# A change to a kernel

A Trainium2 kernel in raw Bass. Each change is traced through the code before it is run; then its result is given, and at the end why.

## The inputs

From the reference program:

~~~python
kernel_name = 'mk_conv_seq_d2_conv_nchw512_r2_9a7dbc'
~~~

The reference program's inputs, by name, type and shape:

~~~text
x: float32 [8, 256, 32, 32]
L0_conv_gamma: float32 [1, 256, 1, 1]
L0_conv_w_qkv: float32 [768, 256]
L0_conv_w_out: float32 [256, 256]
L0_conv_cpb_w0: float32 [64, 2]
L0_conv_cpb_b0: float32 [64]
L0_conv_cpb_w1: float32 [64, 64]
L0_conv_cpb_b1: float32 [64]
L0_conv_cpb_w2: float32 [8, 64]
L0_conv_cpb_b2: float32 [8]
L1_conv_Wf: float32 [32, 256]
L1_conv_bf: float32 [32]
L1_conv_Wg: float32 [32, 256]
L1_conv_bg: float32 [32]
L1_conv_Wh: float32 [256, 256]
L1_conv_bh: float32 [256]
L1_conv_gamma: float32 [1]
~~~

## The kernel

This version passes the check below. Parts that the changes do not touch are left out, as marked.

~~~python
from contextlib import ExitStack
import numpy as np
import concourse.bass as bass
from concourse import mybir
ALU = mybir.AluOpType
ACT = mybir.ActivationFunctionType
AX_X = mybir.AxisListType.X
F32 = mybir.dt.float32
F32R = mybir.dt.float32r
P = 128
HD = 32
HG = P // HD
EPS = 1e-5
LEAK = 0.1
BIG = 3.0e38
BIASED = 3
HP = HG // 2
P_SLOTS = 5
PV_LAG = 2
def two_layer_attention(nc, x, gamma, w_qkv, w_out, w0, b0, w1, b1, w2, b2,
                        Wf, bf, Wg, bg, Wh, bh, gamma1, rel_log, ident_in, out):
    B, C, H, W = x.shape
    N = H * W
    KC = C // P
    NT = N // P
    HALF = 512
    NHALF = N // HALF
    G = C // P
    ROWS = P // W
    DY, DX = 2 * H - 1, 2 * W - 1
    NA = H + (NT - 1) * ROWS
    D0 = w0.shape[0]
    SCALE = HD ** -0.5
    C8 = Wf.shape[0]
    KS = 3 * HD
    TG = NHALF * NT
    x_dram = x.rearrange("b (k p) h w -> b p k (h w)", p=P)
    out_dram = out.rearrange("b (k p) h w -> b p k (h w)", p=P)
    table_dram = nc.dram_tensor("bias_table", [G * HG, DY * DX], F32)
    q_dram = nc.dram_tensor("q_parts", [2, HG, HD, N], F32)
    k_dram = nc.dram_tensor("k_parts", [2, HG, HD, N], F32)
    lines_dram = nc.dram_tensor("bias_lines", [W, G * HG, DY, W], F32)
    with ExitStack() as ctx:
        def sb(name, shape, dt=F32):
            return ctx.enter_context(nc.sbuf_tensor(name, shape, dt))
        def sem(name):
            return ctx.enter_context(nc.semaphore(name))
        psum = ctx.enter_context(nc.psum_tensor("psum", [P, 8, HALF], F32))
        def pair(bank):
            return psum[:, bank:bank + 2, :].rearrange("p a b -> p (a b)")
        ident = sb("ident", [P, P])
        mean_w = sb("mean_w", [P, P])
        eps_col = sb("eps_col", [P, 1])
        wqkvT = sb("wqkvT", [P, KC, 3 * C])
        woutT = sb("woutT", [P, G, C])
        whT = sb("whT", [P, KC, C])
        wfgT = sb("wfgT", [P, KC, 2, KS])
        bfg = sb("bfg", [KS, 2])
        bh_all = sb("bh_all", [P, C])
        gamma_col = sb("gamma_col", [P, KC])
        gamma1_col = sb("gamma1_col", [P, 1])
        bias_lines = sb("bias_lines_sb", [P, G * HG, NA * W])
        xn = sb("xn", [P, KC, N])
        st = sb("st", [P, 2, N], F32R)
        q_stack = sb("q_stack", [KS + 2, G, NHALF, HG, HALF], F32R)
        KMAIN = 3 * N // 4
        k_main = sb("k_main", [KS + 2, HG, KMAIN], F32R)
        k_tail = sb("k_tail", [KS + 2, G, HG, N - KMAIN], F32R)
        vT = sb("vT", [P, NT, C])
        nmax = sb("nmax", [P, HG * NT])
        rowsum = sb("rowsum", [P, HG * NT])
        lnsum = sb("lnsum", [P, HG * NT])
        invsum = sb("invsum", [P, HG * NT])
        shift = sb("shift", [P, HG * NT])
        shift_hi = sb("shift_hi", [P, HG * NT], F32R)
        shift_parts = sb("shift_parts", [P, NHALF, 2, HG * NT // NHALF])
        shift_rows = sb("shift_rows", [HG * NT, NHALF, P], F32R)
        biased = sb("biased", [P, BIASED, N])
        probs = sb("probs", [P, P_SLOTS, 2, HALF])
        o = sb("o", [P, G, N])
        x1 = sb("x1", [P, KC, N])
        fg_stack = sb("fg_stack", [KS, 2, N], F32R)
        nmax1 = sb("nmax1", [P, NT])
        l1 = sb("l1", [P, NT])
        rl1 = sb("rl1", [P, NT])
        squares = st[:].bitcast(F32)
        lnvar = o[:, 1, :]
        rstd = o[:, 1, :]
        attn1 = (probs[:, 0].rearrange("p h n -> p (h n)"), probs[:, 1].rearrange("p h n -> p (h n)"), o[:, 1, :])
        hT = probs[:, 2:4].rearrange("p s h n -> p (s h n)").rearrange("p (t c) -> p t c", c=C)
        HS = 4
        hs = probs[:, 4].rearrange("p h n -> p (h n)").rearrange("p (s c) -> p s c", c=C)
        wraw = probs[:].rearrange("p s h n -> p (s h n)")
        wq_raw = wraw[:, 0:6 * C].rearrange("p (t c) -> p t c", c=C)
        wo_raw = wraw[:, 6 * C:8 * C].rearrange("p (t c) -> p t c", c=C)
        wh_raw = wraw[:, 8 * C:10 * C].rearrange("p (t c) -> p t c", c=C)
        wf_raw = wraw[0:C8, 10 * C:11 * C]
        wg_raw = wraw[0:C8, 11 * C:12 * C]
        mlp = wraw[0:D0, 12 * C:]
        w0T, w1_raw, w1T = mlp[0:2, 0:D0], mlp[:, D0:2 * D0], mlp[:, 2 * D0:3 * D0]
        w2T, w2_raw = mlp[:, 3 * D0:3 * D0 + G * HG], mlp[0:G * HG, 4 * D0:5 * D0]
        b0_col, b1_col = mlp[:, 5 * D0:5 * D0 + 1], mlp[:, 5 * D0 + 1:5 * D0 + 2]
        b2_col = mlp[0:G * HG, 5 * D0 + 2:5 * D0 + 3]
        w0_raw = mlp[:, 6 * D0:6 * D0 + 2]
        room = bias_lines[:].rearrange("p h n -> p (h n)")
        MSTEPS = 9
        MC = DY * DX // MSTEPS
        assert MC * MSTEPS == DY * DX and MC <= HALF
        rel_sb = room[0:2, 0:DY * DX]
        table_sb = room[0:G * HG, DY * DX:2 * DY * DX]
        sum1, sum2, hidden1, hidden2 = (room[0:D0, 2 * DY * DX + 2 * i * MC:2 * DY * DX + 2 * (i + 1) * MC]
                                        .rearrange("p (s n) -> p s n", s=2) for i in range(4))
        weights_loaded = sem("weights_loaded")
        rel_loaded = sem("rel_loaded")
        table_stored = sem("table_stored")
        lines_stored = sem("lines_stored")
        consts_set = sem("consts_set")
        w_turned = sem("w_turned")
        w_kept = sem("w_kept")
        hidden1_mm, hidden1_sum, hidden1_ready = sem("hidden1_mm"), sem("hidden1_sum"), sem("hidden1_ready")
        hidden2_mm, hidden2_sum, hidden2_ready = sem("hidden2_mm"), sem("hidden2_sum"), sem("hidden2_ready")
        table_mm = sem("table_mm")
        table_ready = sem("table_ready")
        credit = {}
        def counted(name, per_batch):
            s = sem(name)
            credit[name] = (s, per_batch)
            return s
        x_loaded = counted("x_loaded", 16)
        res_loaded = counted("res_loaded", 16)
        Q_DMAS = 3 * NHALF * 16
        K_DMAS = 3 * 3 * 16
        q_stored = counted("q_stored", G * 16)
        q_loaded = counted("q_loaded", G * Q_DMAS)
        k_stored = counted("k_stored", G * 16)
        k_loaded = counted("k_loaded", G * K_DMAS)
        rows_loaded = counted("rows_loaded", G * NHALF * 32)
        y_stored = counted("y_stored", 16)
        TENSOR = dict(mean_mm=1, var_mm=1, qk_mm=2 * (NHALF + 1), v_mm=NT, a_mm=G * HG * NT, shift_mm=G * NHALF, s_mm=G * TG * HP,
                      pv_mm=G * TG, proj_mm=KC * NHALF, fg_mm=3, h_mm=NT, s1_mm=NT, sa_mm=NT)
        VECTOR = dict(centered=KC, normed=KC, lo_ready=2 * (NHALF + 1), a_max=G * HG * NT, scaled=G * NHALF,
                      shifted=2 * G * NHALF, split_hi=G * NHALF,
                      parts_ready=G * NHALF, bias_added=G * TG * HP, x1_ready=KC * NHALF, fg_lo=3, h_ready=NT,
                      nmax1_ready=NT, rl1_ready=NT, hs_ready=NT, y_ready=KC * NHALF)
        SCALAR = dict(squared=KC, rstd_ready=2, hi_ready=2 * (NHALF + 1), v_ready=NT, sum_ready=G * HG * NT, ln_ready=2 * G * NHALF,
                      rows_ready=G * NHALF, probs_ready=G * TG * HP, o_ready=G * NHALF, fg_hi=3, e1_ready=NT)
        for kind in (TENSOR, VECTOR, SCALAR):
            for name, n in kind.items():
                counted(name, n)
        lines_loaded = sem("lines_loaded")
        per_batch = {name: k for name, (s, k) in credit.items()}
        SEMS = {name: s for name, (s, k) in credit.items()}
        start = {name: k * (2 if name in ("s_mm", "bias_added", "probs_ready") else 1)
                 for name, k in per_batch.items()}
        def need(eng, name, b, n):
            value = b * per_batch[name] + (start[name] + n)
            if isinstance(value, int):
                if value > 0:
                    eng.wait_ge(SEMS[name], value)
            elif eng is nc.sync:
                need_beside(eng, (lines_stored, 16 * W), (name, b, n))
            else:
                eng.wait_ge(SEMS[name], value)
        def need_beside(eng, constant, *waits):
            values = [(name, b * per_batch[name] + (start[name] + n)) for name, b, n in waits]
            values = [(name, v if isinstance(v, int) else eng.to_reg(v)) for name, v in values]
            eng.wait_ge(*constant)
            for name, v in values:
                eng.wait_ge(SEMS[name], v)
        A_TILES = HG * NT
        HM = A_TILES // NHALF
        QUANTA = 4
        side_0 = [(2 + i, "q", i) for i in range(QUANTA)] + [(5, "high_q", 0), (7, "low_q", 0)]
        side_0 += [(5 + t, "v", t) for t in range(NT)] + [(4 + t, "keep_v", t) for t in range(NT)]
        side_0 += [(10 + i, "k", i) for i in range(QUANTA)] + [(14, "high_k", 0), (16, "low_k", 0)]
        side_0 += [(14 + i, "proj", i) for i in range(KC * NHALF * G)]
        side_0 += [(15 + 2 * j, "add_x", j) for j in range(KC * NHALF)]
        side_0 += [(20 + i, "mean", i) for i in range(QUANTA)] + [(23, "centre", 0), (24, "square", 0)]
        side_0 += [(24 + i, "f", i) for i in range(QUANTA)] + [(27, "high_f", 0), (29, "low_f", 0)]
        side_0 += [(27 + i, "var", i) for i in range(QUANTA)] + [(30, "rstd", 0)]
        side_1 = [(3 + t, "h", t) for t in range(NT)] + [(3 + t, "keep_h", t) for t in range(NT)]
        for t in range(NT):
            at = 6 + 8 * t // 3
            side_1 += [(at, "s1", t), (at, "max1", t), (at, "exp1", t), (at + 2, "scale_h", t)]
            side_1 += [(at + 4 + i, "sa", QUANTA * t + i) for i in range(QUANTA)]
        for side, at in ((side_0, HM), (side_1, HM + 1)):
            side += [(at, "ln", 0), (at + 2, "shift", 0), (at + 4, "turn", 0), (at + 3, "keep_rows", 0)]
        column_0 = [(1, "rstd", 1), (3, "norm", 0), (10, "norm", 1)]
        column_0 += [(5, "shift", 1), (8, "turn", 1), (7, "keep_rows", 1)]
        for kind, half, one, two in (("g", 0, 2, 4), ("g", 1, 8, 10), ("k0", 0, 14, 16), ("k0", 1, 24, 27)):
            column_0 += [(one, kind, 2 * half), (two, kind, 2 * half + 1), (two + 1, "high_" + kind, half),
                         (two + 3, "low_" + kind, half)]
        column_1 = [(i // 2, "add_y", i) for i in range(KC * NHALF)]
        column_1 += [(4, "shift", 1), (7, "turn", 1), (6, "keep_rows", 1)]
        for kind, half, one, two in (("q0", 0, 4, 6), ("q0", 1, 11, 13)):
            column_1 += [(one, kind, 2 * half), (two, kind, 2 * half + 1), (two + 1, "high_" + kind, half),
                         (two + 3, "low_" + kind, half)]
        SIDES = {(0, "rows"): side_0, (0, "columns"): column_0, (1, "rows"): side_1, (1, "columns"): column_1}
        LAYER_1 = ("proj", "add_x", "f", "high_f", "low_f", "g", "high_g", "low_g", "h", "keep_h", "s1", "max1",
                   "exp1", "scale_h", "sa", "add_y")
        AHEAD = ("mean", "centre", "square", "var", "rstd", "norm", "q0", "high_q0", "low_q0", "k0", "high_k0",
                 "low_k0")
        def side_work(g, phase, n, b, first, last):
            for at, kind, arg in SIDES[g, phase]:
                if at != n:
                    continue
                if kind in LAYER_1:
                    if not first:
                        yield kind, arg, b - 1
                elif kind in AHEAD:
                    if not last:
                        yield kind, arg, b + 1
                else:
                    yield kind, arg, b
        SN = TG * HP
        S_SLOTS = 3
        def ring(g, first):
            items = []
            for phase, count in (("rows", A_TILES), ("columns", SN)):
                for n in range(count):
                    items.append((phase, n))
                    for at, kind, arg in SIDES[g, phase]:
                        if at == n and (kind == "turn" or (kind == "s1" and not first)):
                            items.append((kind, arg))
            columns = items.index(("columns", 0))
            assert (len(items) - columns) % S_SLOTS == 0
            banks = [(0, 2)[(n - columns) % 2] for n in range(columns)]
            banks += [(0, 2, 6)[(n - columns) % S_SLOTS] for n in range(columns, len(items))]
            return items, banks
        def bank_of(g, first, item):
            items, banks = ring(g, first)
            return banks[items.index(item)]
        def before_in_bank(g, first, item):
            items, banks = ring(g, first)
            n = items.index(item)
            before = [i for i in range(n) if banks[i] == banks[n]]
            return items[before[-1]] if before else None
        def alone(kinds):
            for schedule in SIDES.values():
                for at, kind, arg in sorted(schedule, key=lambda entry: entry[0]):
                    if kind in kinds:
                        yield kind, arg, B - 1
        def batches(eng, body):
            body(0, first=True, last=False)
            with eng.Fori(1, B - 1) as b:
                body(b, first=False, last=False)
            body(B - 1, first=False, last=True)
        def row_tile(m):
            r, rest = divmod(m, HM)
            h, t = divmod(rest, NT // NHALF)
            return r, h, (NHALF - 1 - r) * (NT // NHALF) + t
        def column_tile(n):
            q, j = divmod(n, HP)
            half, t = divmod(q, NT)
            return half, t, j
        KCHUNKS = (0, N // 2, KMAIN, N)
        LEAD = 3
        def last_in_slot(n):
            return SN - (SN - 1 - n) % BIASED
        def split(g, t, half=NHALF - 1):
            return (1 - t) * NHALF + half + 1 if g == 0 else 2 * NHALF + t + 1
        block = ctx.enter_context(nc.Block())
        @block.sync
        def _(sp):
            for name in ("x_loaded", "res_loaded", "q_stored", "q_loaded", "k_stored", "k_loaded", "rows_loaded",
                         "y_stored"):
                sp.sem_inc(SEMS[name], start[name])
            sp.dma_start(xn[:], x_dram[0]).then_inc(x_loaded, 16)
            n = 0
            for dst, src in (
                (ident[:], ident_in),
                (wq_raw, w_qkv.rearrange("(t p) c -> p t c", p=P)),
                (wo_raw, w_out.rearrange("(t p) c -> p t c", p=P)),
                (wh_raw, Wh.rearrange("(t p) c -> p t c", p=P)),
                (wf_raw, Wf), (wg_raw, Wg),
                (bh_all[:], bh.rearrange("(a c) -> a c", a=1).broadcast_to((P, C))),
                (gamma_col[:, 0:1], gamma[0, 0:P].rearrange("p a b -> p (a b)")),
                (gamma_col[:, 1:2], gamma[0, P:2 * P].rearrange("p a b -> p (a b)")),
                (gamma1_col[:], gamma1.rearrange("(a b) -> a b", a=1).broadcast_to((P, 1))),
                (w0_raw, w0), (w1_raw, w1), (w2_raw, w2),
                (b0_col, b0.rearrange("(a b) -> a b", b=1)),
                (b1_col, b1.rearrange("(a b) -> a b", b=1)),
                (b2_col, b2.rearrange("(a b) -> a b", b=1)),
            ):
                sp.dma_start(dst, src).then_inc(weights_loaded, 16)
                n += 1
            for part in range(KS // HD):
                sp.dma_start(bfg[part * HD:(part + 1) * HD, 0:1],
                             bf.rearrange("(a b) -> a b", b=1)).then_inc(weights_loaded, 16)
                sp.dma_start(bfg[part * HD:(part + 1) * HD, 1:2],
                             bg.rearrange("(a b) -> a b", b=1)).then_inc(weights_loaded, 16)
                n += 2
            assert n == N_WEIGHTS
            sp.dma_start(rel_sb, rel_log).then_inc(rel_loaded, 16)
            def through_dram(dram, store_sem):
                sp.dma_start(dram.ap().rearrange("l h d n -> (h d) l n"), st[:].bitcast(F32)).then_inc(store_sem, 16)
            def q_out(b, g):
                need(sp, "lo_ready", b, split(g, 0))
                need(sp, "q_loaded", b, g * Q_DMAS)
                through_dram(q_dram, q_stored)
            def q_in(b, g, done):
                need(sp, "q_stored", b, 16 * (g + 1))
                need(sp, *done)
                for r, part in enumerate((0, 0, 1)):
                    for half in range(NHALF):
                        sp.dma_start(q_stack[r * HD:(r + 1) * HD, g, half].bitcast(F32),
                                     q_dram.ap()[part, :, :, half * HALF:(half + 1) * HALF]
                                     .rearrange("h d n -> d h n")).then_inc(q_loaded, 16)
            def k_out(b, g):
                need(sp, "lo_ready", b, split(g, 1))
                need(sp, "k_loaded", b, g * K_DMAS)
                through_dram(k_dram, k_stored)
            def k_in(b, g, chunk):
                need(sp, "k_stored", b, 16 * (g + 1))
                cols = slice(KCHUNKS[chunk], KCHUNKS[chunk + 1])
                dst = k_main[:, :, cols] if cols.start < KMAIN else k_tail[:, g]
                for r, part in enumerate((0, 1, 0)):
                    sp.dma_start(dst[r * HD:(r + 1) * HD].bitcast(F32),
                                 k_dram.ap()[part, :, :, cols].rearrange("h d n -> d h n")).then_inc(k_loaded, 16)
            def shift_to_stack(b, g, r):
                need(sp, "rows_ready", b, g * NHALF + r + 1)
                for part in range(2):
                    sp.dma_start(q_stack[KS + part:KS + part + 1, g, NHALF - 1 - r].bitcast(F32)
                                 .rearrange("p h (t n) -> p (h t) n", n=P),
                                 shift_rows[part * HM:(part + 1) * HM, r, :].bitcast(F32)).then_inc(rows_loaded, 16)
            def residual_in(b):
                need(sp, "y_stored", b, 0)
                sp.dma_start(x1[:], x_dram[b]).then_inc(res_loaded, 16)
            def result_out(b):
                need(sp, "y_ready", b, KC * NHALF)
                sp.dma_start(out_dram[b], x1[:]).then_inc(y_stored, 16)
            sp.wait_ge(table_ready, MSTEPS)
            sp.dma_start(table_dram.ap(), table_sb).then_inc(table_stored, 16)
            sp.wait_ge(table_stored, 16)
            for x in range(W):
                src = table_dram.ap().rearrange("h (a w) -> h a w", w=DX)[:, :, W - 1 - x:2 * W - 1 - x]
                sp.dma_start(lines_dram.ap()[x], src).then_inc(lines_stored, 16)
                if x == W // 2:
                    k_out(0, 0)
                elif x == 3 * W // 4:
                    q_out(0, 0)
            for chunk in (2, 0, 1):
                k_in(0, 0, chunk)
            q_in(0, 0, ("s_mm", -1, SN))
            sp.wait_ge(lines_stored, 16 * W)
            for yl in range(ROWS):
                sp.dma_start(bias_lines[yl * W:(yl + 1) * W],
                             lines_dram.ap()[:, :, ROWS - 1 - yl:ROWS - 1 - yl + NA]
                             .rearrange("x h a w -> x h (a w)")).then_inc(lines_loaded, 16)
            def columns_done(b, g, chunk):
                need(sp, "s_mm", b, g * SN + (SN - SN // NHALF) + KCHUNKS[chunk + 1] // P * HP)
            def element(b, first, last):
                q_out(b, 1)
                q_in(b, 1, ("s_mm", b, 0))
                if not last:
                    need(sp, "v_mm", b, NT)
                    need(sp, "qk_mm", b, split(1, 1))
                    sp.dma_start(xn[:], x_dram[b + 1]).then_inc(x_loaded, 16)
                k_out(b, 1)
                k_in(b, 1, 2)
                for r in range(NHALF):
                    shift_to_stack(b, 0, r)
                for chunk in range(2):
                    columns_done(b, 0, chunk)
                    k_in(b, 1, chunk)
                if not last:
                    k_out(b + 1, 0)
                    need(sp, "s_mm", b, SN)
                    k_in(b + 1, 0, 2)
                for r in range(NHALF):
                    shift_to_stack(b, 1, r)
                if not first:
                    result_out(b - 1)
                if not last:
                    q_out(b + 1, 0)
                    q_in(b + 1, 0, ("s_mm", b, SN))
                if not last:
                    for chunk in range(2):
                        columns_done(b, 1, chunk)
                        k_in(b + 1, 0, chunk)
                residual_in(b)
            batches(sp, element)
            result_out(B - 1)
            sp.wait_ge(y_stored, 16 * (B + 1))
        @block.tensor
        def _(pe):
            for name in TENSOR:
                pe.sem_inc(SEMS[name], start[name])
            pe.wait_ge(weights_loaded, 16 * N_WEIGHTS)
            pe.wait_ge(consts_set, 1)
            turned = 0
            for src in tiles_to_turn((wq_raw, wo_raw, wh_raw), (wf_raw, wg_raw), (w0_raw, w1_raw, w2_raw)):
                rows, cols = src.shape
                if turned >= 8:
                    pe.wait_ge(w_kept, turned - 7)
                pe.transpose(psum[0:cols, turned % 8, 0:rows], src, ident[0:rows, 0:rows]).then_inc(w_turned, 1)
                turned += 1
            pe.wait_ge(w_kept, turned)
            def product(quantum, bank, lhsT, src, done, rows=P):
                half, k = divmod(quantum, KC)
                mm = pe.matmul(psum[0:rows, bank + half, :], lhsT(k), src[:, k, half * HALF:(half + 1) * HALF],
                               start=(k == 0), stop=(k == KC - 1))
                if quantum == NHALF * KC - 1:
                    mm.then_inc(SEMS[done], 1)
            def do(kind, arg, b, g, first, last, tail=False):
                if kind == "mean":
                    if arg == 0:
                        need(pe, "x_loaded", b, 16)
                        need(pe, "lo_ready", b - 1, split(1, 1))
                    product(arg, 6, lambda k: mean_w[:], xn, "mean_mm")
                elif kind == "var":
                    if arg == 0:
                        need(pe, "squared", b, KC)
                    product(arg, 6, lambda k: mean_w[:], squares, "var_mm")
                elif kind in ("q", "k"):
                    t = ("q", "k").index(kind)
                    if arg == 0:
                        need(pe, "normed", b, KC)
                        if t == 0:
                            need(pe, "bias_added", b, 0)
                        else:
                            need(pe, "lo_ready", b, split(1, 0))
                    product(arg, 6, lambda k: wqkvT[:, k, t * C + P:t * C + 2 * P], xn, "qk_mm")
                elif kind in ("q0", "k0"):
                    t = ("q0", "k0").index(kind)
                    half, k = divmod(arg, KC)
                    bank = 5 - t * half
                    if k == 0:
                        need(pe, "normed", b, KC)
                        if t == 0 and half:
                            need(pe, "lo_ready", b, split(0, 0, 0))
                        elif t == 0:
                            need(pe, "lo_ready", b, split(0, 1, 0))
                            need(pe, "y_ready", b - 2, KC * NHALF)
                            need(pe, "o_ready", b - 1, NHALF)
                        elif half:
                            need(pe, "o_ready", b - 1, 1)
                        else:
                            need(pe, "fg_lo", b - 2, 3)
                            need(pe, "v_ready", b - 1, NT)
                    mm = pe.matmul(psum[:, bank, :], wqkvT[:, k, t * C:t * C + P],
                                   xn[:, k, half * HALF:(half + 1) * HALF], start=(k == 0), stop=(k == KC - 1))
                    if k == KC - 1:
                        mm.then_inc(SEMS["qk_mm"], 1)
                elif kind == "v":
                    if arg == 0:
                        need(pe, "o_ready", b, 0)
                    elif arg >= 2:
                        need(pe, "v_ready", b, arg - 1)
                    for k in range(KC):
                        mm = pe.matmul(psum[:, 4 + arg % 2, 0:C], xn[:, k, arg * P:(arg + 1) * P],
                                       wqkvT[:, k, 2 * C:3 * C], start=(k == 0), stop=(k == KC - 1))
                    mm.then_inc(SEMS["v_mm"], 1)
                elif kind == "proj":
                    j, gg = divmod(arg, G)
                    c, half = divmod(j, NHALF)
                    if arg == 0:
                        need(pe, "o_ready", b, G * NHALF)
                        if not tail:
# ... lines 460 to 520 left out
            def free_bank(item, b, g, first, last):
                before = before_in_bank(g, first, item)
                if before is not None:
                    kind, n = before
                    if kind == "rows":
                        need(pe, "a_max", b, g * A_TILES + n + 1)
                    elif kind == "s1":
                        need(pe, "nmax1_ready", b - 1, n + 1)
# ... lines 529 to 544 left out
            def beside(g, phase, n, b, first, last):
                for kind, arg, e in side_work(g, phase, n, b, first, last):
                    if kind == "turn":
                        bank = free_bank((kind, arg), b, g, first, last)
                        need(pe, "parts_ready", b, g * NHALF + arg + 1)
                        pe.matmul(psum[0:2 * HM, bank, 0:P], shift_parts[:, arg].rearrange("p l m -> p (l m)"),
                                  ident[:], start=True, stop=True).then_inc(SEMS["shift_mm"], 1)
                    else:
                        do(kind, arg, e, g, first, last)
            def row_tiles(b, g, first, m):
# ... lines 555 to 564 left out
                pe.matmul(psum[:, bank + 1, :], lhsT, back(main, HALF - keys, HALF, KMAIN), start=True,
                          stop=True).then_inc(SEMS["a_mm"], 1)
            def rows_phase(b, g, first, last):
                for m in range(A_TILES):
                    if m >= LEAD:
                        row_tiles(b, g, first, m)
                    beside(g, "rows", m, b, first, last)
            def key_tile(g, h, t):
                if t * P < KMAIN:
                    return k_main[:, h, t * P:(t + 1) * P]
                return k_tail[:, g, h, t * P - KMAIN:(t + 1) * P - KMAIN]
# ... lines 576 to 647 left out
            def element(b, first, last):
                for g in range(G):
                    rows_phase(b, g, first, last)
                    columns_phase(b, g, first, last)
# ... lines 652 to 655 left out
        def _(act):
# ... lines 657 to 659 left out
            def do(kind, arg, b, g, first, last, tail=False):
# ... lines 661 to 704 left out
                elif kind == "ln":
                    u = g * NHALF + arg
                    cols = slice(arg * HM, (arg + 1) * HM)
                    need(act, "sum_ready", b, g * A_TILES + (arg + 1) * HM)
                    need(act, "shifted", b, 2 * u - 2)
                    nc.scalar.activation(lnsum[:, cols], rowsum[:, cols], ACT.Ln).then_inc(SEMS["ln_ready"], 1)
# ... lines 711 to 724 left out
            def output(b, g, half, last):
                if g == 0:
                    need(act, "proj_mm", b - 1, KC * NHALF)
                else:
                    need(act, "sa_mm", b - 1, NT)
                    if not last:
                        need(act, "normed", b + 1, KC)
                need(act, "pv_mm", b, g * TG + (half + 1) * NT)
                nc.scalar.copy(o[:, g, half * HALF:(half + 1) * HALF], psum[:, 4 + half, :]).then_inc(SEMS["o_ready"], 1)
# ... lines 734 to 754 left out
            def element(b, first, last):
                for g in range(G):
                    for m in range(A_TILES):
                        need(act, "a_max", b, g * A_TILES + m + 1)
                        nc.scalar.activation(biased[:, m % BIASED, :], biased[:, m % BIASED, :], ACT.Exp, scale=-1.0,
                                             bias=nmax[:, m:m + 1],
                                             accum_out=rowsum[:, m:m + 1]).then_inc(SEMS["sum_ready"], 1)
                        if m == 2 and g == 1:
                            output(b, 0, 1, last)
                        elif m == 2 and not first:
                            output(b - 1, 1, 1, False)
                        for kind, arg, e in side_work(g, "rows", m, b, first, last):
                            do(kind, arg, e, g, first, last)
                    do("ln", 1, b, g, first, last)
                    for n in range(SN):
                        need(act, "bias_added", b, g * SN + n + 1)
                        if n >= P_SLOTS:
                            need(act, "pv_mm", b, g * TG + (n - P_SLOTS) // HP + 1)
                        elif n == 0:
                            need(act, "pv_mm", b, g * TG)
                            need(act, "sa_mm", b - 2 + g, NT)
                        nc.scalar.activation(probs[:, n % P_SLOTS], biased[:, n % BIASED, :]
                                             .rearrange("p (i n) -> p i n", i=2),
                                             ACT.Exp).then_inc(SEMS["probs_ready"], 1)
                        if n == SN // NHALF + (PV_LAG + 1) * HP - 1:
                            output(b, g, 0, last)
                        for kind, arg, e in side_work(g, "columns", n, b, first, last):
                            do(kind, arg, e, g, first, last)
                if last:
                    output(b, 1, 1, last)
# ... lines 785 to 788 left out
        def _(dve):
# ... lines 790 to 797 left out
            def turned_in(rows, cols):
                nonlocal turned
                turned += 1
                dve.wait_ge(w_turned, turned)
                return psum[0:cols, (turned - 1) % 8, 0:rows]
# ... lines 803 to 819 left out
            def do(kind, arg, b, g, first, last, tail=False):
# ... lines 821 to 842 left out
                                                   ALU.mult, ALU.subtract).then_inc(SEMS["lo_ready"], 1)
                elif kind == "low_k0":
                    cols = slice(arg * HALF, (arg + 1) * HALF)
                    need(dve, "hi_ready", b, split(0, 1, arg))
                    nc.vector.tensor_tensor(st[:, 1, cols], psum[:, 5 - arg, :], st[:, 0, cols].bitcast(F32),
                                            ALU.subtract).then_inc(SEMS["lo_ready"], 1)
                elif kind == "add_x":
                    c, half = divmod(arg, NHALF)
                    cols = slice(half * HALF, (half + 1) * HALF)
                    if arg == 0:
                        need(dve, "res_loaded", b, 16)
                    need(dve, "proj_mm", b, arg + 1)
                    nc.vector.tensor_tensor(x1[:, c, cols], x1[:, c, cols], psum[:, 4 + arg % 2, :],
                                            ALU.add).then_inc(SEMS["x1_ready"], 1)
                elif kind in ("low_f", "low_g"):
                    t = ("low_f", "low_g").index(kind)
                    rows = slice((2 - t) * HD, (3 - t) * HD)
                    cols = slice(arg * HALF, (arg + 1) * HALF) if t else slice(0, N)
                    src = psum[rows, 5, :] if t else pair(4)[rows]
                    need(dve, "fg_hi", b, t + arg + 1)
                    nc.vector.scalar_tensor_tensor(fg_stack[rows, t, cols], src, bfg[rows, t:t + 1],
                                                   fg_stack[rows, t, cols].bitcast(F32), ALU.add,
                                                   ALU.subtract).then_inc(SEMS["fg_lo"], 1)
                elif kind == "shift":
                    u = g * NHALF + arg
                    cols = slice(arg * HM, (arg + 1) * HM)
                    need(dve, "a_max", b, g * A_TILES + (arg + 1) * HM)
                    need(dve, "ln_ready", b, 2 * u + 2)
                    need(dve, "shift_mm", b, u - 1)
                    nc.vector.tensor_tensor(invsum[:, cols], rowsum[:, cols], invsum[:, cols],
                                            ALU.mult).then_inc(SEMS["scaled"], 1)
                    need(dve, "scaled", b, u + 1)
                    nc.vector.scalar_tensor_tensor(lnsum[:, cols], invsum[:, cols], -1.0, lnsum[:, cols],
                                                   ALU.add, ALU.add).then_inc(SEMS["shifted"], 1)
                    need(dve, "shifted", b, 2 * u + 1)
                    nc.vector.tensor_tensor(shift[:, cols], nmax[:, cols], lnsum[:, cols],
                                            ALU.subtract).then_inc(SEMS["shifted"], 1)
                    need(dve, "shifted", b, 2 * u + 2)
                    nc.vector.tensor_copy(shift_hi[:, cols], shift[:, cols]).then_inc(SEMS["split_hi"], 1)
                    need(dve, "split_hi", b, u + 1)
                    nc.vector.tensor_copy(shift_parts[:, arg, 0], shift_hi[:, cols].bitcast(F32))
                    nc.vector.tensor_tensor(shift_parts[:, arg, 1], shift[:, cols], shift_hi[:, cols].bitcast(F32),
                                            ALU.subtract).then_inc(SEMS["parts_ready"], 1)
                elif kind == "keep_h":
                    if arg == 0:
                        need(dve, "pv_mm", b + 1, 0 if tail else TG)
                    need(dve, "h_mm", b, arg + 1)
                    nc.vector.tensor_tensor(hT[:, arg, :], psum[:, 6 + arg % 2, 0:C], bh_all[:],
                                            ALU.add).then_inc(SEMS["h_ready"], 1)
                elif kind == "max1":
                    bank = 2 * (arg % 2) if tail else bank_of(g, first, ("s1", arg))
                    if arg == 0:
                        need(dve, "pv_mm", b + 1, 0 if tail else TG)
                    elif arg == 2 and not tail and not last:
                        need(dve, "normed", b + 2, KC)
                    elif arg >= 3:
                        need(dve, "sa_mm", b, arg - 2)
                    need(dve, "s1_mm", b, arg + 1)
                    nc.vector.tensor_scalar(attn1[arg % 3], pair(bank), -1.0, BIG, ALU.mult, ALU.min,
                                            accum_out=nmax1[:, arg:arg + 1]).then_inc(SEMS["nmax1_ready"], 1)
                elif kind == "scale_h":
                    need(dve, "e1_ready", b, arg + 1)
                    nc.vector.reciprocal(rl1[:, arg:arg + 1], l1[:, arg:arg + 1]).then_inc(SEMS["rl1_ready"], 1)
                    need(dve, "rl1_ready", b, arg + 1)
                    need(dve, "h_ready", b, arg + 1)
                    if arg >= HS:
                        need(dve, "sa_mm", b, arg - HS + 1)
                    nc.vector.tensor_scalar(hs[:, arg % HS, :], hT[:, arg, :], rl1[:, arg:arg + 1], None,
                                            ALU.mult).then_inc(SEMS["hs_ready"], 1)
                elif kind == "add_y":
                    if arg == 0:
                        need(dve, "sa_mm", b, NT)
                    c, half = divmod(arg, NHALF)
                    c = KC - 1 - c
                    cols = slice(half * HALF, (half + 1) * HALF)
                    nc.vector.scalar_tensor_tensor(x1[:, c, cols], psum[:, 4 + 2 * c + half, :],
                                                   gamma1_col[:, 0:1], x1[:, c, cols], ALU.mult,
                                                   ALU.add).then_inc(SEMS["y_ready"], 1)
            for step in range(MSTEPS + 2):
                m = step
                if m < MSTEPS:
                    dve.wait_ge(hidden1_sum, m + 1)
                    if m >= 2:
                        dve.wait_ge(hidden2_mm, m - 1)
                    nc.vector.scalar_tensor_tensor(hidden1[:, m % 2], sum1[:, m % 2], LEAK, sum1[:, m % 2],
                                                   ALU.mult, ALU.max).then_inc(hidden1_ready, 1)
                m = step - 1
                if 0 <= m < MSTEPS:
                    dve.wait_ge(hidden2_sum, m + 1)
                    if m >= 2:
                        dve.wait_ge(table_mm, m - 1)
                    nc.vector.scalar_tensor_tensor(hidden2[:, m % 2], sum2[:, m % 2], LEAK, sum2[:, m % 2],
                                                   ALU.mult, ALU.max).then_inc(hidden2_ready, 1)
                m = step - 2
                if m >= 0:
                    dve.wait_ge(table_mm, m + 1)
                    nc.vector.tensor_scalar(table_sb[:, m * MC:(m + 1) * MC], psum[0:G * HG, 4 + m % 2, 0:MC],
                                            b2_col, None, ALU.add).then_inc(table_ready, 1)
                for at, kind, arg in ((2, "centre", 0), (6, "norm", 0), (6, "norm", 1)):
                    if step == at:
                        do(kind, arg, 0, 1, True, False)
            for kind, arg in (("low_k0", 0), ("low_k0", 1), ("low_q0", 0), ("low_q0", 1)):
                do(kind, arg, 0, 1, True, False)
            def element(b, first, last):
                for g in range(G):
                    for m in range(A_TILES):
                        r, h, t = row_tile(m)
                        a0 = (H - ROWS - ROWS * t) * W
                        free = (("sum_ready", b, g * A_TILES + m - BIASED + 1) if m >= BIASED else
                                ("probs_ready", b, (g - 1) * SN + last_in_slot(m)))
                        need_beside(dve, (lines_loaded, 16 * ROWS), ("a_mm", b, g * A_TILES + m + 1), free)
                        nc.vector.tensor_tensor_reduce(biased[:, m % BIASED, :], pair(bank_of(g, first, ("rows", m))),
                                                       bias_lines[:, g * HG + h, a0:a0 + N], -1.0, BIG, ALU.add,
                                                       ALU.min, nmax[:, m:m + 1]).then_inc(SEMS["a_max"], 1)
                        for kind, arg, e in side_work(g, "rows", m, b, first, last):
                            do(kind, arg, e, g, first, last)
                    for n in range(SN):
                        half, t, j = column_tile(n)
                        a0 = (half * (H // NHALF) - ROWS * t + H - ROWS) * W
                        need(dve, "s_mm", b, g * SN + n + 1)
                        if n >= BIASED:
                            need(dve, "probs_ready", b, g * SN + n - BIASED + 1)
                        else:
                            need(dve, "sum_ready", b, g * A_TILES + last_in_slot(n))
                        bank = bank_of(g, first, ("columns", n))
                        nc.vector.tensor_tensor(biased[:, n % BIASED, :].rearrange("p (i n) -> p i n", i=2),
                                                psum[:, bank:bank + 2, :],
                                                bias_lines[:, g * HG + 2 * j:g * HG + 2 * j + 2, a0:a0 + HALF],
                                                ALU.add).then_inc(SEMS["bias_added"], 1)
                        for kind, arg, e in side_work(g, "columns", n, b, first, last):
                            do(kind, arg, e, g, first, last)
            batches(dve, element)
            for kind, arg, b in alone(LAYER_1):
                do(kind, arg, b, 1, False, False, tail=True)
N_WEIGHTS = 16 + 6
def back(ap, start, count, total):
    first = total - 1 - start
    stop = first - count
    return ap[:, first:(stop if stop >= 0 else None):-1]
def tiles_to_turn(square, narrow, small):
    for raw in square:
        for t in range(raw.shape[1]):
            for k in range(raw.shape[2] // P):
                yield raw[:, t, k * P:(k + 1) * P]
    for raw in narrow:
        for k in range(raw.shape[1] // P):
            yield raw[:, k * P:(k + 1) * P]
    yield from small
_INS = ["x", "L0_conv_gamma", "L0_conv_w_qkv", "L0_conv_w_out", "L0_conv_cpb_w0", "L0_conv_cpb_b0",
        "L0_conv_cpb_w1", "L0_conv_cpb_b1", "L0_conv_cpb_w2", "L0_conv_cpb_b2", "L1_conv_Wf", "L1_conv_bf",
        "L1_conv_Wg", "L1_conv_bg", "L1_conv_Wh", "L1_conv_bh", "L1_conv_gamma"]
_OUTS = [((8, 256, 32, 32), "float32")]
def shape_constants(side):
    d = np.arange(1 - side, side, dtype=np.float32)
    line = (np.sign(d) * np.log(np.abs(d) + np.float32(1.0))).astype(np.float32)
    dy, dx = np.meshgrid(line, line, indexing="ij")
    return [np.stack([dy.ravel(), dx.ravel()]), np.eye(P, dtype=np.float32)]
def kernel(**inputs):
    import concourse.bacc as bacc
    from concourse.bass_utils import run_bass_kernel_spmd
    nc = bacc.Bacc("TRN2", target_bir_lowering=False, num_devices=1)
    arrays, args = {}, []
    named = [(n, np.ascontiguousarray(inputs[n])) for n in _INS]
    named += list(zip(("rel_log", "identity"), shape_constants(inputs["x"].shape[2])))
    for name, a in named:
        arrays[f"in_{name}_dram"] = a
        args.append(nc.dram_tensor(f"in_{name}_dram", a.shape, mybir.dt.from_np(a.dtype), kind="ExternalInput").ap())
    for i, (shape, dtype) in enumerate(_OUTS):
        args.append(nc.dram_tensor(f"out_{i}_dram", shape, mybir.dt.from_np(np.dtype(dtype)),
                                   kind="ExternalOutput").ap())
    two_layer_attention(nc, *args)
    r = run_bass_kernel_spmd(nc, [arrays], core_ids=[0])
    return r.results[0]["out_0_dram"]
~~~

## The check

Each version is built for the chip and then run in the instruction-level simulator with its race detector on. The run must end, and the outputs must be finite and agree with the reference within bounds. A version can fail by a data race, a semaphore race, a deadlock, NaN or inf, wrong values, a read of memory that it has not written, or a refusal by the build. The simulator fills memory that was never written with NaN and refuses most reads of bytes that still belong to an earlier tile.

## Change 1, to the kernel above

~~~diff
--- before.py
+++ after.py
@@ -147,7 +147,7 @@
         for kind in (TENSOR, VECTOR, SCALAR):
             for name, n in kind.items():
                 counted(name, n)
-        lines_loaded = sem("lines_loaded")
+        lines_loaded = [sem(f"lines_loaded_{h}") for h in range(G * HG)]
         per_batch = {name: k for name, (s, k) in credit.items()}
         SEMS = {name: s for name, (s, k) in credit.items()}
         start = {name: k * (2 if name in ("s_mm", "bias_added", "probs_ready") else 1)
@@ -337,16 +337,16 @@
                 sp.dma_start(lines_dram.ap()[x], src).then_inc(lines_stored, 16)
                 if x == W // 2:
                     k_out(0, 0)
-                elif x == 3 * W // 4:
-                    q_out(0, 0)
+            q_out(0, 0)
             for chunk in (2, 0, 1):
                 k_in(0, 0, chunk)
             q_in(0, 0, ("s_mm", -1, SN))
             sp.wait_ge(lines_stored, 16 * W)
-            for yl in range(ROWS):
-                sp.dma_start(bias_lines[yl * W:(yl + 1) * W],
-                             lines_dram.ap()[:, :, ROWS - 1 - yl:ROWS - 1 - yl + NA]
-                             .rearrange("x h a w -> x h (a w)")).then_inc(lines_loaded, 16)
+            for h in range(G * HG):
+                for yl in range(ROWS):
+                    sp.dma_start(bias_lines[yl * W:(yl + 1) * W, h],
+                                 lines_dram.ap()[:, h, ROWS - 1 - yl:ROWS - 1 - yl + NA]
+                                 .rearrange("x a w -> x (a w)")).then_inc(lines_loaded[h], 16)
             def columns_done(b, g, chunk):
                 need(sp, "s_mm", b, g * SN + (SN - SN // NHALF) + KCHUNKS[chunk + 1] // P * HP)
             def element(b, first, last):
@@ -950,7 +950,7 @@
                         a0 = (H - ROWS - ROWS * t) * W
                         free = (("sum_ready", b, g * A_TILES + m - BIASED + 1) if m >= BIASED else
                                 ("probs_ready", b, (g - 1) * SN + last_in_slot(m)))
-                        need_beside(dve, (lines_loaded, 16 * ROWS), ("a_mm", b, g * A_TILES + m + 1), free)
+                        need_beside(dve, (lines_loaded[g * HG + h], 16 * ROWS), ("a_mm", b, g * A_TILES + m + 1), free)
                         nc.vector.tensor_tensor_reduce(biased[:, m % BIASED, :], pair(bank_of(g, first, ("rows", m))),
                                                        bias_lines[:, g * HG + h, a0:a0 + N], -1.0, BIG, ALU.add,
                                                        ALU.min, nmax[:, m:m + 1]).then_inc(SEMS["a_max"], 1)
~~~

### Trace

1. The diff, hunk by hunk.
 - `lines_loaded = sem("lines_loaded")` becomes a list of `G * HG` semaphores. It is a set-up name in none of the `credit` tables.
 - In the sync block, `q_out(0, 0)` leaves the `x` loop (it stood at `x == 3 * W // 4`) and now follows the loop. It touches `st`, `q_dram`, `lo_ready`, `q_loaded`, `q_stored`.
 - The `bias_lines` load, four DMAs over all heads, becomes one DMA per head and `yl`, each incrementing `lines_loaded[h]`. It touches `bias_lines`, `lines_dram` and the list.
 - In the vector rows loop, the constant wait becomes `(lines_loaded[g * HG + h], 16 * ROWS)`.

2. Sizes. The output is 8 x 256 x 32 x 32, so B = 8, C = 256, H = W = 32, N = 1024, KC = G = 2, NT = 8, NHALF = 2, HG = 4, ROWS = 4, NA = 32 + 7 * 4 = 60, DY = DX = 63, A_TILES = 32, HM = 16. The list has 8 entries, named `lines_loaded_0` to `lines_loaded_7`.

3. Are there enough semaphores? The plain ones printed are weights_loaded, rel_loaded, table_stored, lines_stored, consts_set, w_turned, w_kept, six hidden ones, table_mm and table_ready: 15. The counted ones are 8 for DMA, 13 in `TENSOR`, 16 in `VECTOR`, 11 in `SCALAR`: 48. With one `lines_loaded` that makes 64; now it is 71. The Trainium skill's overview gives 256 hardware semaphores per NeuronCore, of which some are reserved; 7 more should still fit.

4. The list comprehension reads `sem`, `G` and `HG`. Its `h` is local to the comprehension, and `sem` is a closure function, so the names resolve. `per_batch` and `SEMS` come from `credit` alone, so they are unaffected.

5. Shapes of the new DMA. Destination `bias_lines[yl * W:(yl + 1) * W, h]`: 32 partitions by 60 * 32 = 1920 floats. Source `lines_dram.ap()[:, h, ROWS - 1 - yl:ROWS - 1 - yl + NA]`: [32, 60, 32], folded to [32, 1920]. In `lines_dram` of shape [W, 8, 63, 32] the `a` step is 32 elements and the `w` step is 1, so `(a w)` folds to one contiguous run. For yl = 0 the slice is 3:63, within DY = 63; for yl = 3 it is 0:60. For h = 7, yl = 3 the destination is partitions 96 to 127, columns 13440 to 15360 of the row: exactly the end of the tensor (8 * 1920 = 15360). The partition step is one row on dim 0 only, so the operand is regular.

6. Do the 32 DMAs cover the same bytes as the four did? Before, yl fixed 32 partitions and all 8 heads; now each (h, yl) fixes 32 partitions and one head. The 8 x 4 rectangles tile [128, 8, 1920] without overlap, and the source offset `ROWS - 1 - yl` is unchanged. The content is identical.

7. Counts. Each `lines_loaded[h]` receives four increments of 16, total 64, from yl = 0..3. The waiter asks for 16 * ROWS = 64, the full total, and no later increment exists. Could different DMAs' partial completions meet a lower wait? There is no lower wait on these semaphores. The skill's DMA page says only the full count means all data landed; here the full count of all four DMAs is what is awaited, whatever order they complete in.

8. Which heads does the vector engine wait for? `row_tile(m)`: r, rest = divmod(m, 16); h, t = divmod(rest, 4). m = 0 gives h = 0, t = 4; m = 4 gives h = 1; m = 15 gives h = 3, t = 7; m = 31 gives r = 1, h = 3, t = 3. The read is `bias_lines[:, g * HG + h, a0:a0 + N]` and the wait uses the same `g * HG + h`. Every row read follows its own head's wait on the same queue. The column bound also holds: t = 0 gives a0 = 28 * 32 = 896, ending at 1920.

9. The columns loop has no `lines_loaded` wait. It reads heads `g * HG + 2 * j` and `+1`, with j = 0, 1, so heads 0..3 for g = 0 and 4..7 for g = 1. The loop stands after all 32 row tiles of the same g in program order, and m = 0, 4, 8, 12 have waited on all four heads. So heads are awaited before any column read. In the first element with g = 0, heads 4..7 may still be arriving, but no printed read touches them until g = 1.

10. Does any write into `bias_lines` collide with `room`? `rel_sb`, `table_sb` and the sums and hiddens live in its first columns on low partitions. The per-head loads still follow `sp.wait_ge(lines_stored, 16 * W)`. That follows `sp.wait_ge(table_stored, 16)`, so the read of `table_sb` has landed, and that follows `table_ready` at 9. `table_ready` number 9 waits on `table_mm` at 9, which rests on the hidden chain through `hidden2_ready` and `hidden1_ready`. All users of `room` end before the loads.

11. `lines_dram` reads: 32 stores of 16 each give 512 = 16 * W, awaited before the loads. The position of that wait is unchanged.

12. Moving `q_out(0, 0)`: could it starve something? It waits `lo_ready` for `split(0, 0)` = 4 and `q_loaded` with n = 0, then stores `st` to `q_dram`. The vector engine reaches `low_k0` twice and `low_q0` twice before `element`, with no `lines_loaded` wait in front. Part of `low_q0` is left out; any need it has for `st` to be free points at `k_stored`, and `k_out(0, 0)` remains at x = 16, ahead of the move. The lines stores for x = 24..31 that now precede `q_out` carry no waits, so no cycle arises.

13. Who needs `q_stored` earlier? `q_in(0, 0, ...)` waits `q_stored` and still comes after `q_out`, with `k_in` between, which waits only `k_stored`. The order k_out, q_out, k_in, q_in on the sync queue is the same as before.

14. `need_beside` unpacks `*constant` as (semaphore, 64); the list entry is a semaphore object, so the call form is unchanged. In the `Fori` body, g and h are Python integers, and the constant wait is already satisfied from the first element.

15. Leftover uses of the bare name? The printed code has one, changed in the diff. Columns_phase, free_bank, row_tiles and other lines are partly left out; no printed line suggests another use, because tensor and scalar code do not read `bias_lines` where it is shown. This is the residual doubt.

16. Weighing. The riskiest new access is the column read of heads that the loop does not wait for. It is closed by `need_beside(dve, (lines_loaded[g * HG + h], 16 * ROWS), ...)` running over h = 0..3 in the rows loop first. The second is the later `q_out(0, 0)`, which delays only the store. No fault was met; the forecast is that the version passes.

Verdict before the run: it passes the check (chance of passing: 93 in 100).

### Result

The version passed the check.

## Why change 1 passed

A near version failed with a semaphore race:

~~~text
SemaphoreRace: DVE (I-5442) waits for semaphore $163 lines_loaded >= 64, which can be met by SP (I-146) (incremented it to 16), SP (I-147) (incremented it to 32), SP (I-148) (incremented it to 48), SP (I-149) (incremented it to 64) and also by SP (I-167) (incremented it to 352), SP (I-168) (incremented it to 368), SP (I-169) (incremented it to 384), SP (I-170) (incremented it to 400): on hardware the wait may pass after either.
~~~

From that version to this one:

~~~diff
--- before.py
+++ after.py
@@ -148,5 +148,5 @@
             for name, n in kind.items():
                 counted(name, n)
-        lines_loaded = sem("lines_loaded")
+        lines_loaded = [sem(f"lines_loaded_{h}") for h in range(G * HG)]
         per_batch = {name: k for name, (s, k) in credit.items()}
         SEMS = {name: s for name, (s, k) in credit.items()}
@@ -347,5 +347,5 @@
                     sp.dma_start(bias_lines[yl * W:(yl + 1) * W, h],
                                  lines_dram.ap()[:, h, ROWS - 1 - yl:ROWS - 1 - yl + NA]
-                                 .rearrange("x a w -> x (a w)")).then_inc(lines_loaded, 16)
+                                 .rearrange("x a w -> x (a w)")).then_inc(lines_loaded[h], 16)
             def columns_done(b, g, chunk):
                 need(sp, "s_mm", b, g * SN + (SN - SN // NHALF) + KCHUNKS[chunk + 1] // P * HP)
@@ -951,5 +951,5 @@
                         free = (("sum_ready", b, g * A_TILES + m - BIASED + 1) if m >= BIASED else
                                 ("probs_ready", b, (g - 1) * SN + last_in_slot(m)))
-                        need_beside(dve, (lines_loaded, 16 * ROWS * (g * HG + h + 1)), ("a_mm", b, g * A_TILES + m + 1), free)
+                        need_beside(dve, (lines_loaded[g * HG + h], 16 * ROWS), ("a_mm", b, g * A_TILES + m + 1), free)
                         nc.vector.tensor_tensor_reduce(biased[:, m % BIASED, :], pair(bank_of(g, first, ("rows", m))),
                                                        bias_lines[:, g * HG + h, a0:a0 + N], -1.0, BIG, ALU.add,
~~~

The place where this could most easily have broken is the split of the load itself. Four DMAs on one semaphore became 32, and the vector engine can now start on a head before the other heads have landed.

The line that keeps it right is `lines_loaded = [sem(f"lines_loaded_{h}") for h in range(G * HG)]`. Each semaphore gets exactly four increments of 16, and `(lines_loaded[g * HG + h], 16 * ROWS)` asks for 64, all of them. No other DMA can supply any part of that count.

The near version kept one semaphore and waited for `16 * ROWS * (g * HG + h + 1)`, which for every head but the last is a partial count of a total of 512. Its message shows `lines_loaded >= 64` met by I-146 to I-149, the four loads of head 0, and also by I-167 to I-170. Counting from I-146, those are loads 22 to 25, of heads 5 and 6. All came from SP, but issue order there is not completion order.

The message fits what the Trainium skill's DMA page says: completion is not FIFO per issuing engine, and transfers in flight that share one semaphore can fill each other's partial count, for which the page advises one semaphore per in-flight slot. The earlier passing kernel shared one semaphore safely because its only wait asked for the full 64. What the near version would read on a chip was not run; stale bias lines are possible by the same page.

The trace in hindsight. The forecast was right. Step 7 decided it: four increments per semaphore, a wait for the full 64, and no lower wait that partial completions could meet. Steps 8 and 9 matched each row read, then each column read, to its head's wait.

Two details are false. Step 12 says "the lines stores for x = 24..31 that now precede `q_out`". The store for x = 24 already preceded it, since `sp.dma_start` stands before the `elif`; the newly preceding stores are x = 25..31, seven of them. The conclusion stands, as they carry no waits. Step 15 counts one printed use of the bare name; besides the definition there were two, the load's `.then_inc(lines_loaded, 16)` and the vector engine's wait, and the diff changes both.

Step 12 also touched a left-out part of `low_q0`, and step 15 left unseen uses of the bare name open. The pass settles both for the simulator.

To carry over. When one load is split into several DMAs so that a consumer can start early, check that every wait asks for the full count of a semaphore that only its own DMAs increment, or that every increment it does not count is ordered after the wait or after the increments it counts. A partial count on a shared semaphore can be met by later transfers that are ordered after neither, even when one engine issues them all.
